# A change to a kernel

A Trainium2 kernel in raw Bass. Each change is traced through the code before it is run; then its result is given, and at the end why.

## The inputs

From the reference program:

~~~python
kernel_name = 'mk_adj_resnorm_d4_adj_r2_d7a6da'
~~~

The reference program's inputs, by name, type and shape:

~~~text
x: float32 [128, 64, 256]
adj: float32 [128, 64, 64]
nodemask: bool [128, 64]
L0_gnn_W_qkv: float32 [256, 1536]
L0_gnn_W_out: float32 [512, 256]
L0_gnn_b_out: float32 [256]
L1_gnn_W: float32 [256, 512]
L2_gnn_W1: float32 [512, 256]
L2_gnn_b1: float32 [512]
L2_gnn_gamma: float32 [512]
L2_gnn_beta: float32 [512]
L2_gnn_W2: float32 [256, 512]
L2_gnn_b2: float32 [256]
L3_gnn_Wqk: float32 [256, 256]
L3_gnn_bqk: float32 [256]
L3_gnn_Wl: float32 [256, 256]
L3_gnn_bl: float32 [256]
L3_gnn_Wr: float32 [256, 256]
L3_gnn_Wd: float32 [256, 1]
L3_gnn_bd: float32 [256]
~~~

## The kernel

This version passes the check below. Parts that the changes do not touch are left out, as marked.

~~~python
from contextlib import ExitStack
import concourse.bass as bass
from concourse import mybir
ALU = mybir.AluOpType
ACT = mybir.ActivationFunctionType
AX = mybir.AxisListType
F32 = mybir.dt.float32
F32R = mybir.dt.float32r
BF16 = mybir.dt.bfloat16
U8 = mybir.dt.uint8
P = 128
N = 64
D = 256
B = 128
H = 8
DH = 64
HID = 512
T = 4
GRP = B * N // (T * P)
TOK = T * P
C = D // P
HP = H // 2
HC = HID // P
NBIAS = HID + 3 * D
EPS_LN = 1e-5
MIX = 0.33
BIG = 2.0 ** 120
SCHEDULE = [
# ... lines 29 to 44 left out
FILLS = {"graph_a": ["ht"], "graph_b": ["cnt"], "graph_c": ["sym"], "graph_m": ["meanT"], "graph_d": ["gT"],
# ... lines 46 to 48 left out
BANK = {}
PER_BANK = [0] * 8
# ... lines 51 to 62 left out
BEFORE = {}
# ... lines 64 to 66 left out
READ_OUT = {
# ... lines 68 to 73 left out
PER = {
# ... lines 75 to 85 left out
    "spread_hi": 2, "spread_lo": 2, "relu_ready": 4, "stats_h": 4, "mv_h": 4, "var_h": 4, "rstd_h": 4, "h_ready": 4,
    "hT_hi": 4, "hT_lo": 4, "down_ready": 2,
    "sum2_ready": 2, "stats2": 4, "mv2": 4, "var2": 2, "rstd2": 2, "x3_ready": 2,
    "z_ready": 2, "gate_ready": 2, "xg_ready": 2, "turn3_hi": 2, "turn3_lo": 2, "qk_tanh": 2, "qk_hi": 2,
    "qk_lo": 2,
    "sim_ready": 1, "simsum": 1, "simeps": 1, "simrec": 1, "s_ready": 1, "sT_ready": 1, "agg3_hi": 2, "agg3_lo": 2,
    "sum3_ready": 2, "stats3": 4, "mv3": 4, "var3": 2, "rstd3": 2, "x4_ready": 2,
}
def graph_layers(nc, x, x_t, adj, adj_row0, mask_rows, wqkv, w_out, b_out, w_mean_t, w1_t, b1, gamma_c, beta_c, w2_t, b2,
                 wqk_t, bqk_c, wl_t, bl, wr_t, wd_r, bd_r, ident_c, ones3_c, mrow_c, out):
    with ExitStack() as ctx:
        def sb(name, shape, dt=F32):
            return ctx.enter_context(nc.sbuf_tensor(name, shape, dt))
        def split(name, shape):
            return [sb(name + "_hi", shape, F32R), sb(name + "_lo", shape, F32R)]
        def part(pair, *at):
            return [p[at] for p in pair]
        wq = split("wq", [P, C, H * DH])
        wk = split("wk", [P, C, H * DH])
        wv = split("wv", [P, C, H * DH])
        wo = split("wo", [P, HP, D])
        wm = split("wm", [P, 2 * C, D])
        w1 = split("w1", [P, C, HID])
        w2 = split("w2", [P, HC, D])
        wqk = split("wqk", [P, C, D])
        wlr = split("wlr", [P, 2 * C, D])
# ... lines 112 to 117 left out
        bout = sb("bout", [P, D])
        wd = sb("wd", [P, D])
        bd = sb("bd", [P, D])
        gam = sb("gam", [P, HC])
        bet = sb("bet", [P, HC])
        bqk = sb("bqk", [P, C])
# ... lines 124 to 139 left out
        prob = sb("prob", [P, T, HP, 2, N])
# ... lines 141 to 144 left out
        pT = sb("pT", [P, 2, HP, P])
# ... lines 146 to 151 left out
        meanA = sb("meanA", [P, T, P])
        meanT = sb("meanT", [P, T, P])
        hT0 = sb("hT0", [P, T, P])
        bhT = sb("bhT", [P, T, P])
# ... lines 156 to 164 left out
        hT = split("hT", [P, HC, TOK])
        x1T = part(hT, slice(None), slice(0, C))
        aggT = part(hT, slice(None), slice(C, 2 * C))
        qkT = x1T
        agg3 = aggT
        spT = split("spT", [P, C, TOK])
        xgT = spT
        r = sb("r", [P, T, HID])
        qkraw = r[:, 0:C, :]
        yw = sb("yw", [P, T, D])
        gate = r[:, C:2 * C, :].rearrange("p a (b d) -> p (a b) d", d=D)
        xg = yw
# ... lines 177 to 187 left out
        rstd = [sb(f"rstd{i}", [P, T]) for i in range(5)]
        def lent(ap, n, m):
            return ap.rearrange("p (c n) -> p c n", n=m)[:, 0:n, :]
        def flat(ap):
            return ap.rearrange("p t n -> p (t n)")
        probf = prob[:, :, :, :, :].rearrange("p t h e n -> p (t h e n)")
        raw_q, raw_k, raw_v = r[:, 0:2, :], r[:, 2:4, :], lent(flat(xl[1][:, :, :]), C, HID)
        raw_o, raw_m, raw_1 = xl[2][:, :, :], yw[:, :, :], lent(flat(xl[0][:, :, :]), C, HID)
        raw_2 = lent(probf[:, 0:HC * D], HC, D)
        raw_lr = lent(pT[:, :, :, :].rearrange("p t a n -> p (t a n)"), HC, D)
        raw_qk = lent(flat(hT0[:, :, :]), C, D)
        biasrow = probf[0:1, HC * D:HC * D + HID + 2 * D]
        trow = flat(meanT[0:1, :, :])[:, 0:D]
        rem = [flat(gmat[0:1, :, :]), flat(gT[0:1, :, :])]
        bank = [ctx.enter_context(nc.psum_tensor(f"bank{i}", [P, 512], F32)) for i in range(8)]
        SEM = {n: ctx.enter_context(nc.semaphore(n)) for n in PER}
        full = [ctx.enter_context(nc.semaphore(f"bank{i}_full")) for i in range(8)]
        weights_in = ctx.enter_context(nc.semaphore("weights_in"))
        qkv_in = ctx.enter_context(nc.semaphore("qkv_in"))
        bias_in = ctx.enter_context(nc.semaphore("bias_in"))
        t_full = ctx.enter_context(nc.semaphore("t_full"))
        t_ready = ctx.enter_context(nc.semaphore("t_ready"))
        bias_ready = ctx.enter_context(nc.semaphore("bias_ready"))
        weights_ready = ctx.enter_context(nc.semaphore("weights_ready"))
        early_in = ctx.enter_context(nc.semaphore("early_in"))
        zero_ready = ctx.enter_context(nc.semaphore("zero_ready"))
        parted = ctx.enter_context(nc.semaphore("parted"))
        setup_dve = ctx.enter_context(nc.semaphore("setup_dve"))
        def count(sem, g, k, back=0):
            n = g * PER[sem] + (k - back * PER[sem])
            return (zero_ready, 4) if isinstance(n, int) and n <= 0 else (SEM[sem], n)
        def apart(eng, g):
            if not isinstance(g, int):
                eng.sem_inc(parted, 1)
        def unit(k):
            return prob[:, k - k % 2:k - k % 2 + 2, :, k % 2, :]
        def rows_of(ap):
            return ap.rearrange("p t h n -> p (t h) n")
        def bank_of(fill, i):
            return bank[BANK[(fill, i)][0]]
        def filled(fill, i, g, back=0):
            b, c = BANK[(fill, i)]
            n = g * PER_BANK[b] + (c + 1 - back * PER_BANK[b])
            return (zero_ready, 4) if isinstance(n, int) and n <= 0 else (full[b], n)
        def emptied(fill, i, g):
            b, (f, j), back = BEFORE[(fill, i)]
            if f in ("s_even", "s_odd"):
                return count("shift_ready", g, 2 * j + 1 + (f == "s_odd"), back)
            return count(READ_OUT[f], g, j + 1, back)
        def now_full(ins, fill, i):
            ins.then_inc(full[BANK[(fill, i)][0]], 1)
# ... lines 239 to 247 left out
        def run(steps, n, a, b, c):
            group = {"N": n, "A": a, "B": b, "C": c}
            for stream, name, i in SCHEDULE:
                if group[stream] is not None and name in steps:
                    steps[name](group[stream], i)
# ... lines 253 to 260 left out
        def _(sp):
            sp.dma_start(mcst[:, :], mrow_c).then_inc(early_in, 16)
            sp.dma_start(ident[:, :], ident_c).then_inc(early_in, 16)
            sp.dma_start(onesf[:, :], ones3_c).then_inc(early_in, 16)
            wqkv_v = wqkv.rearrange("(c k) (h i d) -> i c k h d", k=P, h=H, i=3)
            def load(n, a, b):
                if n is not None:
                    sp.wait_ge(*count("xT_lo", n, 2, 1))
                    for c in range(C):
                        sp.dma_start(xTin[:, c, :], xT_g[n][:, c, :]).then_inc(SEM["xT_in"], 16)
                if a is not None:
                    sp.wait_ge(*count("mask_rows", a, 2, 1))
                    apart(sp, a)
                    sp.dma_start(masks[:, :], mask_g[a]).then_inc(SEM["mask_in"], 16)
                    sp.wait_ge(*count("mix_sum", a, 1, 1))
                    sp.dma_start(adjA[:, :, :], adj_g[a]).then_inc(SEM["adjA_in"], 16)
                    sp.wait_ge(*count("sum0_ready", a, 2, 1))
                    sp.dma_start(xin[:, :, :], x_g[a]).then_inc(SEM["x_in"], 16)
                if b is not None:
                    sp.wait_ge(*count("meanA_ready", b, 1, 1))
                    sp.wait_ge(*count("sim_ready", b, 1, 1))
                    if isinstance(b, int) and b == 0:
                        sp.wait_ge(zero_ready, 1)
                    for h in range(2):
                        sp.dma_start(adjB[h * N:(h + 1) * N, :, h * N:(h + 1) * N],
                                     adj_h[b, h]).then_inc(SEM["adjB_in"], 16)
            def store(b):
                for i in range(2):
                    sp.wait_ge(*count("x4_ready", b, i + 1))
                    sp.dma_start(out_g[b][:, 2 * i:2 * i + 2, :], xl[3][:, 2 * i:2 * i + 2, :]).then_inc(SEM["out_done"], 16)
            load(0, None, None)
            for i, w in enumerate((raw_q, raw_k, raw_v)):
                for c in range(C):
                    sp.dma_start(w[:, c, :].rearrange("p (h d) -> p h d", h=H), wqkv_v[i, c]).then_inc(qkv_in, 16)
            for dst, src in ((raw_2, w2_t), (raw_o, w_out), (raw_m, w_mean_t), (raw_1, w1_t), (raw_qk, wqk_t),
                             (raw_lr[:, 0:C, :], wl_t), (raw_lr[:, C:2 * C, :], wr_t)):
                sp.dma_start(dst, src.rearrange("(c k) n -> k c n", k=P)).then_inc(weights_in, 16)
            sp.dma_start(bqk[:, :], bqk_c).then_inc(weights_in, 16)
            sp.dma_start(row0[:, :], adj_row0).then_inc(weights_in, 16)
            load(1, 0, None)
            load(2, 1, 0)
            with sp.Fori(1, GRP - 2) as g:
                load(g + 2, g + 1, g)
                store(g - 1)
            load(None, GRP - 1, GRP - 2)
            store(GRP - 3)
            load(None, None, GRP - 1)
            store(GRP - 2)
            store(GRP - 1)
            sp.wait_ge(*count("out_done", GRP - 1, 32))
        @block.gpsimd
        def _(pool):
# ... lines 313 to 318 left out
            def bias_parts(src, lo, n):
                at = slice(lo, lo + n)
                first, second = rem[0][:, 0:n], rem[1][:, 0:n]
                before = split_steps[0]
                split_steps[0] += 6
                pool.tensor_copy(bias3[0:1, at], src).then_inc(bias_ready, 1)
                pool.wait_ge(bias_ready, before + 1)
                pool.tensor_tensor(first, src, bias3[0:1, at], ALU.subtract).then_inc(bias_ready, 1)
                pool.wait_ge(bias_ready, before + 2)
                pool.tensor_copy(bias3[32:33, at], first).then_inc(bias_ready, 1)
                pool.wait_ge(bias_ready, before + 3)
                pool.tensor_copy(second, bias3[32:33, at]).then_inc(bias_ready, 1)
                pool.wait_ge(bias_ready, before + 4)
                pool.tensor_tensor(second, first, second, ALU.subtract).then_inc(bias_ready, 1)
                pool.wait_ge(bias_ready, before + 5)
                pool.tensor_copy(bias3[64:65, at], second).then_inc(bias_ready, 1)
                pool.wait_ge(bias_ready, before + 6)
            pool.wait_ge(bias_in, 16 * 8)
            bias_parts(biasrow[:, 0:HID], 0, HID)
            bias_parts(biasrow[:, HID:HID + 2 * D], HID, 2 * D)
            def keys(g, i):
                if isinstance(g, int) and g == 0 and i == 1:
                    pool.wait_ge(t_ready, 1)
                    bias_parts(trow, HID + 2 * D, D)
            def residual(g, i):
                pool.wait_ge(*count("x_in", g, 16))
                pool.tensor_tensor(xin[:, :, :], xin[:, :, :],
                                   bout[:, :].rearrange("p (a d) -> p a d", a=1).broadcast_to([P, T, D]),
                                   ALU.add).then_inc(SEM["xb_ready"], 1)
            def inv_root(g, layer, name, lo, hi, k):
                pool.wait_ge(*count(f"mv{name}", g, hi))
                n = "_h" if layer == 4 else str(layer)
                apart(pool, g)
                pool.tensor_scalar(var[layer][:, lo:hi], mv[layer][:, lo:hi, 1], EPS_LN, None,
                                   ALU.add).then_inc(SEM[f"var{n}"], 1)
                pool.wait_ge(*count(f"var{n}", g, k + 1))
                pool.tensor_tensor(rstd[layer][:, lo:hi], var[layer][:, lo:hi], negh[:, lo:hi],
                                   ALU.pow).then_inc(SEM[f"rstd{n}"], 1)
            def graph_a(g, i):
                pool.wait_ge(*count("rdeg_ready", g, 1))
                pool.wait_ge(*count("adjB_in", g, 32))
                pool.wait_ge(*filled("meanT", 0, g, 1))
                pool.tensor_tensor(meanA[:, :, :], adjB[:, :, :],
                                   rdeg[:, :].rearrange("p (t a) -> p t a", a=1).broadcast_to([P, T, P]),
                                   ALU.mult).then_inc(SEM["meanA_ready"], 1)
            def graph_b(g, i):
                pool.wait_ge(*count("be_ready", g, 1))
                pool.wait_ge(*count("ht_ready", g, 1))
                pool.tensor_tensor(bhT[:, :, :], hT0[:, :, :],
                                   be[:, :].rearrange("p (t a) -> p t a", a=1).broadcast_to([P, T, P]),
                                   ALU.mult).then_inc(SEM["bht_ready"], 1)
            def gate_argument(g, i):
                pool.wait_ge(*filled("turn_h", HC - 1, g))
                pool.tensor_tensor(gate[:, :, :], wd[:, :].rearrange("p (a d) -> p a d", a=1).broadcast_to([P, T, D]),
                                   deg[:, :].rearrange("p (t a) -> p t a", a=1).broadcast_to([P, T, D]),
                                   ALU.mult).then_inc(SEM["z_ready"], 1)
                pool.wait_ge(*count("z_ready", g, 1))
                pool.tensor_tensor(gate[:, :, :], gate[:, :, :],
                                   bd[:, :].rearrange("p (a d) -> p a d", a=1).broadcast_to([P, T, D]),
                                   ALU.add).then_inc(SEM["z_ready"], 1)
            def split_low(g, i):
                for c in range(C):
                    pool.wait_ge(*count("xT_hi", g, c + 1))
                    pool.tensor_tensor(xT[1][:, c, :], xTin[:, c, :], xT[0][:, c, :].bitcast(F32),
                                       ALU.subtract).then_inc(SEM["xT_lo"], 1)
            steps = {
                "mask": residual, "k": keys, "graph_a": graph_a, "graph_b": graph_b, "gate": gate_argument, "split_low": split_low,
                "out0": lambda g, i: inv_root(g, 0, "0", 2 * i, 2 * i + 2, i),
                "mean": lambda g, i: inv_root(g, 1, "1", 2 * i, 2 * i + 2, i),
                "hyper": lambda g, i: inv_root(g, 2, "2", 2 * i, 2 * i + 2, i),
# ... lines 389 to 393 left out
        def _(act):
            def row(ap, n=P):
                return ap.rearrange("(a n) -> a n", a=1).broadcast_to([n, ap.shape[0]])
            act.dma_start(gam[:, :], gamma_c).then_inc(bias_in, 16)
            act.dma_start(bet[:, :], beta_c).then_inc(bias_in, 16)
            act.dma_start(biasrow[:, 0:HID], row(b1, 1)).then_inc(bias_in, 16)
            act.dma_start(biasrow[:, HID:HID + D], row(b2, 1)).then_inc(bias_in, 16)
            act.dma_start(biasrow[:, HID + D:HID + 2 * D], row(bl, 1)).then_inc(bias_in, 16)
            act.dma_start(bout[:, :], row(b_out)).then_inc(bias_in, 16)
            act.dma_start(wd[:, :], row(wd_r)).then_inc(bias_in, 16)
            act.dma_start(bd[:, :], row(bd_r)).then_inc(bias_in, 16)
            def split(g, i):
                for c in range(C):
                    act.wait_ge(*count("xT_in", g, 32))
                    act.wait_ge(*filled("v", T - 1, g, 1))
                    act.activation(xT[0][:, c, :], xTin[:, c, :], ACT.Copy).then_inc(SEM["xT_hi"], 1)
            def copy_out(g, fill, i, dst, ready, func=ACT.Copy, **kw):
                act.wait_ge(*filled(fill, i, g))
                src = bank_of(fill, i)
                act.activation(dst, src[:, :], func, **kw).then_inc(SEM[ready], 1)
            def mixmat(g, i):
                act.wait_ge(*count("adjA_in", g, 16))
                act.activation(expA[:, :, :], adjA[:, :, :], ACT.Exp, scale=-1.0).then_inc(SEM["expA_ready"], 1)
            def val(g, i):
                act.wait_ge(*filled("v", i, g))
                src = bank_of("v", i)[:, :].rearrange("n (p e d) -> n e p d", e=2, d=DH)
                for gr in range(2):
                    for e in range(2):
                        ins = act.activation(v[e * N:(e + 1) * N, i, gr, :, :], src[gr * N:(gr + 1) * N, e], ACT.Copy)
                ins.then_inc(SEM["v_ready"], 1)
            def shift(g, k):
                act.wait_ge(*count("shift_ready", g, k + 1))
                act.activation(rows_of(unit(k)), rows_of(unit(k)), ACT.Exp,
                               scale=float(DH) ** -0.5).then_inc(SEM["exp_ready"], 1)
            def pv(g, i):
                act.wait_ge(*filled("oT", i, g))
                src = bank_of("oT", i)
                ins = act.activation(oT[0][:, :, (i % 2) * P:(i % 2 + 1) * P],
                                     src[:, :].rearrange("p (a n) -> p a n", a=HP), ACT.Copy)
                ins.then_inc(SEM["oT_hi"], 1)
            def graph_a(g, i):
                act.wait_ge(*filled("ht", 0, g))
                src = bank_of("ht", 0)
                ins = act.activation(flat(hT0[:, :, :]), src[:, 0:T * P // 2].bitcast(BF16), ACT.Copy)
                ins.then_inc(SEM["ht_ready"], 1)
            def up(g, i):
                copy_out(g, "up", i, r[:, i, :], "relu_ready", ACT.Relu)
            def down(g, i):
                copy_out(g, "down", i, flat(yw[:, 2 * i:2 * i + 2, :]), "down_ready")
            def hyper(g, i):
                act.wait_ge(*count("z_ready", g, 2))
                act.activation(gate[:, 2 * i:2 * i + 2, :], gate[:, 2 * i:2 * i + 2, :], ACT.Tanh,
                               scale=0.5).then_inc(SEM["gate_ready"], 1)
            def qk(g, i):
                copy_out(g, "qk", i, qkraw[:, i, :], "qk_tanh", ACT.Tanh, scale=0.25, bias=bqk[:, i:i + 1])
            steps = {
                "split": split, "mixmat": mixmat, "v": val, "shift": shift, "pv": pv, "graph_a": graph_a, "up": up,
                "down": down, "hyper": hyper, "qk": qk,
# ... lines 452 to 466 left out
        def _(dve):
            done = [0]
            def setup(ins):
                done[0] += 1
                ins.then_inc(setup_dve, 1)
                dve.wait_ge(setup_dve, done[0])
# ... lines 473 to 475 left out
            done[0] = 2
            def split_weight(pair, src):
                setup(dve.tensor_copy(pair[0][:, :, :], src))
                dve.tensor_tensor(pair[1][:, :, :], src, pair[0][:, :, :].bitcast(F32),
                                  ALU.subtract).then_inc(weights_ready, 1)
            dve.wait_ge(qkv_in, 16 * 3 * C)
            split_weight(wq, raw_q)
            split_weight(wk, raw_k)
            split_weight(wv, raw_v)
            def other_weights():
                dve.wait_ge(weights_in, 16 * 9)
                dve.wait_ge(bias_in, 16 * 8)
                dve.wait_ge(t_full, 1)
                dve.tensor_copy(trow, bank[7][0:1, 0:D]).then_inc(t_ready, 1)
                for c in range(HC):
                    ins = dve.tensor_scalar(raw_2[:, c, :], raw_2[:, c, :], gam[:, c:c + 1], None, ALU.mult)
                setup(ins)
                setup(dve.tensor_scalar(raw_lr, raw_lr, 0.5, None, ALU.mult))
                setup(dve.tensor_scalar(bqk[:, :], bqk[:, :], 0.5, None, ALU.mult))
                for pair, src in ((wo, raw_o), (wm, raw_m), (w1, raw_1), (w2, raw_2), (wqk, raw_qk), (wlr, raw_lr)):
                    split_weight(pair, src)
            def wide(ap, n):
                return ap.rearrange("p (t a) -> p t a", a=1).broadcast_to([ap.shape[0], ap.shape[1], n])
            def low_part(g, fill, i, lo, hi, name):
                dve.wait_ge(*count(f"{name}_hi", g, i + 1))
                src = bank_of(fill, i)[:, :]
                if len(lo.shape) == 3:
                    src = src.rearrange("p (a n) -> p a n", a=lo.shape[1])
                dve.tensor_tensor(lo, src, hi.bitcast(F32), ALU.subtract).then_inc(SEM[f"{name}_lo"], 1)
            def low_chunk(pair, fill, name):
                return lambda g, i: low_part(g, fill, i, pair[1][:, i, :], pair[0][:, i, :], name)
            def pv(g, i):
                at = slice((i % 2) * P, (i % 2 + 1) * P)
                low_part(g, "oT", i, oT[1][:, :, at], oT[0][:, :, at], "oT")
            def keys(g, i):
                if isinstance(g, int) and g == 0 and i == 1:
                    other_weights()
            def norm(g, layer, src, lo, hi):
                n = "_h" if layer == 4 else str(layer)
                for t in range(lo, hi):
                    dve.bn_stats(stats[layer][:, t, :], src[:, t, :]).then_inc(SEM[f"stats{n}"], 1)
                for t in range(lo, hi):
                    dve.wait_ge(*count(f"stats{n}", g, t + 1))
                    apart(dve, g)
                    dve.bn_aggr(mv[layer][:, t, :], stats[layer][:, t, :]).then_inc(SEM[f"mv{n}"], 1)
            def scale(g, layer, x, lo, hi, ready, k):
                n = "_h" if layer == 4 else str(layer)
                dve.wait_ge(*count(f"rstd{n}", g, k + 1))
                for t in range(lo, hi):
                    ins = dve.tensor_scalar(x[:, t, :], x[:, t, :], mv[layer][:, t, 0:1],
                                            rstd[layer][:, t:t + 1], ALU.subtract, ALU.mult)
                ins.then_inc(SEM[ready], 1)
# ... lines 528 to 571 left out
            def out0(g, i):
                lo, hi = 2 * i, 2 * i + 2
                dve.wait_ge(*filled("out0", i, g))
                src = bank_of("out0", i)
                dve.wait_ge(*count("xb_ready", g, 1))
                ins = dve.tensor_tensor(flat(xl[0][:, lo:hi, :]), src[:, :], flat(xin[:, lo:hi, :]), ALU.add)
                ins.then_inc(SEM["sum0_ready"], 1)
                dve.wait_ge(*count("sum0_ready", g, i + 1))
                norm(g, 0, xl[0], lo, hi)
# ... lines 581 to 611 left out
            def mean(g, i):
                lo, hi = 2 * i, 2 * i + 2
                dve.wait_ge(*filled("mean", i, g))
                src = bank_of("mean", i)
                dve.wait_ge(*count("x1_ready", g, 2))
                dve.wait_ge(*count("out_done", g, 32, 1))
                ins = dve.scalar_tensor_tensor(out=flat(xl[1][:, lo:hi, :]), in0=src[:, :], scalar=0.0,
                                               in1=flat(xl[0][:, lo:hi, :]), op0=ALU.max, op1=ALU.add)
                ins.then_inc(SEM["sum1_ready"], 1)
                dve.wait_ge(*count("sum1_ready", g, i + 1))
                norm(g, 1, xl[1], lo, hi)
            def up(g, i):
                dve.wait_ge(*count("relu_ready", g, i + 1))
                norm(g, 4, r, i, i + 1)
                if i > 0:
                    scale(g, 4, r, i - 1, i, "h_ready", i - 1)
                if i == T - 1:
                    scale(g, 4, r, i, i + 1, "h_ready", i)
            def qk(g, i):
                dve.wait_ge(*count("qk_tanh", g, i + 1))
                dve.tensor_scalar(qkT[0][:, i, :], qkraw[:, i, :], 1.0, None, ALU.add).then_inc(SEM["qk_hi"], 1)
                dve.wait_ge(*count("qk_hi", g, i + 1))
                dve.scalar_tensor_tensor(out=qkT[1][:, i, :], in0=qkraw[:, i, :], scalar=1.0,
                                         in1=qkT[0][:, i, :].bitcast(F32), op0=ALU.add,
                                         op1=ALU.subtract).then_inc(SEM["qk_lo"], 1)
            def hyper(g, i):
                lo, hi = 2 * i, 2 * i + 2
                dve.wait_ge(*filled("hyper", i, g))
                src = bank_of("hyper", i)
                dve.wait_ge(*count("x2_ready", g, 2))
                ins = dve.scalar_tensor_tensor(out=flat(xl[2][:, lo:hi, :]), in0=flat(xl[1][:, lo:hi, :]), scalar=2.0,
                                               in1=src[:, :], op0=ALU.mult, op1=ALU.add)
                ins.then_inc(SEM["sum2_ready"], 1)
                dve.wait_ge(*count("sum2_ready", g, i + 1))
                norm(g, 2, xl[2], lo, hi)
# ... lines 647 to 654 left out
            def simi(g, i):
                dve.wait_ge(*filled("sim", 0, g))
                src = bank_of("sim", 0)
                dve.wait_ge(*count("adjB_in", g, 32))
                ins = dve.tensor_tensor(flat(sim[:, :, :]), src[:, :], flat(adjB[:, :, :]), ALU.mult)
                ins.then_inc(SEM["sim_ready"], 1)
                dve.wait_ge(*count("sim_ready", g, 1))
                dve.tensor_reduce(simsum[:, :], sim[:, :, :], AX.X, ALU.add).then_inc(SEM["simsum"], 1)
                dve.wait_ge(*count("simsum", g, 1))
                dve.tensor_scalar(simeps[:, :], simsum[:, :], 64e-6, None, ALU.add).then_inc(SEM["simeps"], 1)
                dve.wait_ge(*count("simeps", g, 1))
                dve.reciprocal(simrec[:, :], simeps[:, :]).then_inc(SEM["simrec"], 1)
                dve.wait_ge(*count("simrec", g, 1))
                dve.tensor_tensor(smat[:, :, :], sim[:, :, :], wide(simrec[:, :], P), ALU.mult).then_inc(SEM["s_ready"], 1)
            def out3(g, i):
                lo, hi = 2 * i, 2 * i + 2
# ... lines 671 to 675 left out
                dve.wait_ge(*count("sum3_ready", g, i + 1))
                norm(g, 3, xl[3], lo, hi)
            steps = {
                "mask": mask, "mixmat": mixmat, "k": keys, "shift": shift, "soft": soft, "pv": pv, "out0": out0,
                "graph_a": graph_a, "graph_b": graph_b, "graph_c": graph_c, "mean": mean, "up": up, "hyper": hyper,
                "qk": qk, "sim": simi, "out3": out3, "gated": gated,
                "scale0": lambda g, i: scale(g, 0, xl[0], 2 * i, 2 * i + 2, "x1_ready", i),
# ... lines 683 to 689 left out
        @block.tensor
        def _(pe):
            pe.wait_ge(setup_dve, 2)
            pe.wait_ge(weights_in, 16 * 9)
            pe.wait_ge(bias_in, 16 * 8)
            for c in range(HC):
                ins = pe.matmul(bank[7][0:1, 0:D], bet[:, c:c + 1], raw_2[:, c, :], start=(c == 0), stop=(c == HC - 1))
            ins.then_inc(t_full, 1)
            pe.wait_ge(weights_ready, 3)
            def product(out_ap, pairs, bias=None):
                if bias is not None:
                    pe.matmul(out_ap, ones3[0:96, :], bias3[:, bias[0]:bias[1]], start=True, stop=False)
                for j, (l, rr) in enumerate(pairs):
                    pe.matmul(out_ap, l[0], rr[0], start=(bias is None and j == 0), stop=False)
                    pe.matmul(out_ap, l[0], rr[1], start=False, stop=False)
                    ins = pe.matmul(out_ap, l[1], rr[0], start=False, stop=(j == len(pairs) - 1))
                return ins
            def tile_of(pair, c, t):
                return [x[:, c, t * P:(t + 1) * P] for x in pair]
            def chunk(pair, c, cols=slice(None)):
                return [x[:, c, cols] for x in pair]
            def mixmat(g, i):
                pe.wait_ge(*count("mask_rows", g, 2))
                pe.wait_ge(*emptied("mixmat", 0, g))
                dst = bank_of("mixmat", 0)
                apart(pe, g)
                for t in range(T):
                    ins = pe.matmul(dst[:, t * N:(t + 1) * N], mi[:, t, :], mj[:, t, :],
                                    start=True, stop=True)
                now_full(ins, "mixmat", 0)
            def proj(name, w, g, i):
                pe.wait_ge(*count("xT_lo", g, 2))
                pe.wait_ge(*emptied(name, i, g))
                dst = bank_of(name, i)
                now_full(product(dst[:, :], [(chunk(w, c, slice(i * P, (i + 1) * P)), chunk(xT, c)) for c in range(C)]), name, i)
            def val(g, i):
                pe.wait_ge(*emptied("v", i, g))
                dst = bank_of("v", i)
                now_full(product(dst[:, :], [(tile_of(xT, c, i), chunk(wv, c)) for c in range(C)]), "v", i)
            def score(g, i):
                if isinstance(g, int) and g == 0 and i == 0:
                    pe.wait_ge(weights_ready, 9)
                    pe.wait_ge(bias_ready, 18)
                pe.wait_ge(*count("q_ready", g, HP))
                pe.wait_ge(*count("k_ready", g, HP))
                pe.wait_ge(*emptied("s_odd", i, g))
                dst = [bank_of("s_even", i), bank_of("s_odd", i)]
                apart(pe, g)
                for e in range(2):
                    for k in range(2):
                        pe.matmul(dst[e][:, k * HP * N:(k + 1) * HP * N], mi[:, 2 * i + k, :],
                                  mj[:, 2 * i + k:2 * i + k + 1, :].broadcast_to([4, HP, N]),
                                  start=(k == 0), stop=False, skip_group_check=True)
                ins = None
                for k in range(2):
                    for p in range(HP):
                        for gr in range(2):
                            for e in range(2):
                                tok = slice((2 * i + k) * P + gr * N, (2 * i + k) * P + (gr + 1) * N)
                                col = (k * HP + p) * N
                                ins0, ins = ins, pe.matmul(dst[e][gr * N:(gr + 1) * N, col:col + N],
                                                qT[e * DH:(e + 1) * DH, p, tok], kT[e * DH:(e + 1) * DH, p, tok],
                                                start=False, stop=(k == 1 and p == HP - 1), skip_group_check=True)
                now_full(ins0, "s_even", i)
                now_full(ins, "s_odd", i)
# ... lines 755 to 762 left out
            def pv(g, i):
                pe.wait_ge(*count("pT_ready", g, i + 1))
                pe.wait_ge(*count("v_ready", g, i + 1))
                pe.wait_ge(*emptied("oT", i, g))
                dst = bank_of("oT", i)
                apart(pe, g)
                for p in range(HP):
                    for gr in range(2):
                        for e in range(2):
                            rows = slice(e * N, (e + 1) * N)
                            ins = pe.matmul(dst[rows, p * P + gr * N:p * P + (gr + 1) * N], v[rows, i, gr, p, :],
                                            pT[rows, i % 2, p, gr * N:(gr + 1) * N], start=True, stop=True,
                                            skip_group_check=True)
                now_full(ins, "oT", i)
            def two_tiles(name, i, pairs_of, bias=None):
                dst = bank_of(name, i)
                for k in range(2):
                    ins = product(dst[:, k * D:(k + 1) * D], pairs_of(2 * i + k), bias)
                now_full(ins, name, i)
            def out0(g, i):
                pe.wait_ge(*count("oT_lo", g, 2 * i + 2))
                pe.wait_ge(*emptied("out0", i, g))
                two_tiles("out0", i, lambda t: [(tile_of(oT, p, t % 2), chunk(wo, p)) for p in range(HP)])
            def turned(name, g, i, src, ready, n):
# ... lines 787 to 791 left out
                now_full(ins, name, i)
            def graph_a(g, i):
                pe.wait_ge(*count("edge_ready", g, 1))
                pe.wait_ge(*emptied("ht", 0, g))
# ... lines 796 to 830 left out
            def gathered(name, g, i, src, mat):
                pe.wait_ge(*emptied(name, i, g))
                dst = bank_of(name, i)
                for t in range(T):
                    ins = pe.matmul(dst[:, t * P:(t + 1) * P], src[:, t, i * P:(i + 1) * P], mat[:, t, :],
                                    start=True, stop=True)
                now_full(ins, name, i)
            def agg(g, i):
                pe.wait_ge(*count("meanT_ready", g, 1))
                gathered("agg", g, i, xl[0], meanT)
            def mean(g, i):
                pe.wait_ge(*count("turn1_lo", g, 2))
                pe.wait_ge(*count("agg_lo", g, 2))
                two_tiles("mean", i, lambda t: [(tile_of(x1T, c, t), chunk(wm, c)) for c in range(C)]
                          + [(tile_of(aggT, c, t), chunk(wm, C + c)) for c in range(C)])
            def spread(g, i):
                pe.wait_ge(*count("x2_ready", g, 2))
                pe.wait_ge(*count("gT_ready", g, 1))
                gathered("spread", g, i, xl[1], gT)
            def up(g, i):
                pe.wait_ge(*count("spread_lo", g, 2))
                pe.wait_ge(*emptied("up", i, g))
                dst = bank_of("up", i)
                now_full(product(dst[:, :], [(tile_of(spT, c, i), chunk(w1, c)) for c in range(C)], (0, HID)), "up", i)
            def down(g, i):
                pe.wait_ge(*count("hT_lo", g, HC))
                pe.wait_ge(*emptied("down", i, g))
                two_tiles("down", i, lambda t: [(tile_of(hT, c, t), chunk(w2, c)) for c in range(HC)],
                          (HID + 2 * D, NBIAS))
            def hyper(g, i):
                pe.wait_ge(*count("down_ready", g, i + 1))
                pe.wait_ge(*emptied("hyper", i, g))
                dst = bank_of("hyper", i)
                for k in range(2):
                    half = dst[:, k * D:(k + 1) * D]
                    pe.matmul(half, ones3[0:96, :], bias3[:, HID:HID + D], start=True, stop=False)
                    ins = pe.matmul(half, gT[:, 2 * i + k, :], yw[:, 2 * i + k, :], start=False, stop=True)
                now_full(ins, "hyper", i)
            def qk(g, i):
                pe.wait_ge(*count("turn3_lo", g, 2))
                pe.wait_ge(*emptied("qk", i, g))
                dst = bank_of("qk", i)
                now_full(product(dst[:, :], [(chunk(wqk, c, slice(i * P, (i + 1) * P)), chunk(xgT, c)) for c in range(C)]), "qk", i)
            def simi(g, i):
                pe.wait_ge(*count("qk_lo", g, 2))
                pe.wait_ge(*emptied("sim", 0, g))
                dst = bank_of("sim", 0)
                for t in range(T):
                    ins = product(dst[:, t * P:(t + 1) * P], [(tile_of(qkT, c, t), tile_of(qkT, c, t)) for c in range(C)])
                now_full(ins, "sim", 0)
            def turn_s(g, i):
                pe.wait_ge(*count("s_ready", g, 1))
                pe.wait_ge(*emptied("turn_s", 0, g))
                dst = bank_of("turn_s", 0)
                for t in range(T):
                    ins = pe.transpose(dst[:, t * P:(t + 1) * P], smat[:, t, :], ident[:, :])
                now_full(ins, "turn_s", 0)
            def agg3_(g, i):
                pe.wait_ge(*count("sT_ready", g, 1))
                gathered("agg3", g, i, xg, sT)
            def out3(g, i):
                pe.wait_ge(*count("agg3_lo", g, 2))
                pe.wait_ge(*emptied("out3", i, g))
                two_tiles("out3", i, lambda t: [(tile_of(agg3, c, t), chunk(wlr, c)) for c in range(C)]
                          + [(tile_of(xgT, c, t), chunk(wlr, C + c)) for c in range(C)], (HID + D, HID + 2 * D))
# ... lines 896 to 907 left out
def kernel(**inputs):
# ... lines 909 to 936 left out
    for name, arr in arrays.items():
        arr = _np.ascontiguousarray(arr)
        maps[f"in_{name}"] = arr
        args.append(nc.dram_tensor(f"in_{name}", arr.shape, _mybir.dt.from_np(arr.dtype), kind="ExternalInput").ap())
    out = nc.dram_tensor("out_x", (B, N, D), F32, kind="ExternalOutput").ap()
# ... lines 942 to 945 left out
~~~

## The check

Each version is built for the chip and then run in the instruction-level simulator with its race detector on. The run must end, and the outputs must be finite and agree with the reference within bounds. A version can fail by a data race, a semaphore race, a deadlock, NaN or inf, wrong values, a read of memory that it has not written, or a refusal by the build. The simulator fills memory that was never written with NaN and refuses most reads of bytes that still belong to an earlier tile.

## Change 1, to the kernel above

~~~diff
--- before.py
+++ after.py
@@ -86,8 +86,7 @@
     "spread_hi": 2, "spread_lo": 2, "relu_ready": 4, "stats_h": 4, "mv_h": 4, "var_h": 4, "rstd_h": 4, "h_ready": 4,
     "hT_hi": 4, "hT_lo": 4, "down_ready": 2,
     "sum2_ready": 2, "stats2": 4, "mv2": 4, "var2": 2, "rstd2": 2, "x3_ready": 2,
-    "z_ready": 2, "gate_ready": 2, "xg_ready": 2, "turn3_hi": 2, "turn3_lo": 2, "qk_tanh": 2, "qk_hi": 2,
-    "qk_lo": 2,
+    "z_ready": 2, "gate_ready": 2, "xg_ready": 2, "turn3_hi": 2, "turn3_lo": 2, "qk_tanh": 2, "qk_ready": 2,
     "sim_ready": 1, "simsum": 1, "simeps": 1, "simrec": 1, "s_ready": 1, "sT_ready": 1, "agg3_hi": 2, "agg3_lo": 2,
     "sum3_ready": 2, "stats3": 4, "mv3": 4, "var3": 2, "rstd3": 2, "x4_ready": 2,
 }
@@ -165,12 +164,11 @@
         hT = split("hT", [P, HC, TOK])
         x1T = part(hT, slice(None), slice(0, C))
         aggT = part(hT, slice(None), slice(C, 2 * C))
-        qkT = x1T
         agg3 = aggT
         spT = split("spT", [P, C, TOK])
         xgT = spT
         r = sb("r", [P, T, HID])
-        qkraw = r[:, 0:C, :]
+        qkT = r[:, 0:C, :]
         yw = sb("yw", [P, T, D])
         gate = r[:, C:2 * C, :].rearrange("p a (b d) -> p (a b) d", d=D)
         xg = yw
@@ -190,20 +188,18 @@
             return ap.rearrange("p (c n) -> p c n", n=m)[:, 0:n, :]
         def flat(ap):
             return ap.rearrange("p t n -> p (t n)")
-        probf = prob[:, :, :, :, :].rearrange("p t h e n -> p (t h e n)")
         raw_q, raw_k, raw_v = r[:, 0:2, :], r[:, 2:4, :], lent(flat(xl[1][:, :, :]), C, HID)
         raw_o, raw_m, raw_1 = xl[2][:, :, :], yw[:, :, :], lent(flat(xl[0][:, :, :]), C, HID)
-        raw_2 = lent(probf[:, 0:HC * D], HC, D)
-        raw_lr = lent(pT[:, :, :, :].rearrange("p t a n -> p (t a n)"), HC, D)
+        raw_2, raw_lr = lent(flat(raw_q), HC, D), lent(flat(raw_k), HC, D)
         raw_qk = lent(flat(hT0[:, :, :]), C, D)
-        biasrow = probf[0:1, HC * D:HC * D + HID + 2 * D]
+        b1row, b2row = flat(bhT[0:1, :, :]), flat(meanA[0:1, :, :])
         trow = flat(meanT[0:1, :, :])[:, 0:D]
         rem = [flat(gmat[0:1, :, :]), flat(gT[0:1, :, :])]
         bank = [ctx.enter_context(nc.psum_tensor(f"bank{i}", [P, 512], F32)) for i in range(8)]
         SEM = {n: ctx.enter_context(nc.semaphore(n)) for n in PER}
         full = [ctx.enter_context(nc.semaphore(f"bank{i}_full")) for i in range(8)]
         weights_in = ctx.enter_context(nc.semaphore("weights_in"))
-        qkv_in = ctx.enter_context(nc.semaphore("qkv_in"))
+        qkv_in = [ctx.enter_context(nc.semaphore(f"{n}_weights_in")) for n in "qkv"]
         bias_in = ctx.enter_context(nc.semaphore("bias_in"))
         t_full = ctx.enter_context(nc.semaphore("t_full"))
         t_ready = ctx.enter_context(nc.semaphore("t_ready"))
@@ -289,12 +285,20 @@
                     sp.wait_ge(*count("x4_ready", b, i + 1))
                     sp.dma_start(out_g[b][:, 2 * i:2 * i + 2, :], xl[3][:, 2 * i:2 * i + 2, :]).then_inc(SEM["out_done"], 16)
             load(0, None, None)
+            def matrix(dst, src):
+                sp.dma_start(dst, src.rearrange("(c k) n -> k c n", k=P)).then_inc(weights_in, 16)
             for i, w in enumerate((raw_q, raw_k, raw_v)):
                 for c in range(C):
-                    sp.dma_start(w[:, c, :].rearrange("p (h d) -> p h d", h=H), wqkv_v[i, c]).then_inc(qkv_in, 16)
-            for dst, src in ((raw_2, w2_t), (raw_o, w_out), (raw_m, w_mean_t), (raw_1, w1_t), (raw_qk, wqk_t),
-                             (raw_lr[:, 0:C, :], wl_t), (raw_lr[:, C:2 * C, :], wr_t)):
-                sp.dma_start(dst, src.rearrange("(c k) n -> k c n", k=P)).then_inc(weights_in, 16)
+                    sp.dma_start(w[:, c, :].rearrange("p (h d) -> p h d", h=H), wqkv_v[i, c]).then_inc(qkv_in[i], 16)
+            matrix(raw_o, w_out)
+            matrix(raw_1, w1_t)
+            sp.wait_ge(weights_ready, 1)
+            matrix(raw_2, w2_t)
+            matrix(raw_m, w_mean_t)
+            matrix(raw_qk, wqk_t)
+            sp.wait_ge(weights_ready, 2)
+            matrix(raw_lr[:, 0:C, :], wl_t)
+            matrix(raw_lr[:, C:2 * C, :], wr_t)
             sp.dma_start(bqk[:, :], bqk_c).then_inc(weights_in, 16)
             sp.dma_start(row0[:, :], adj_row0).then_inc(weights_in, 16)
             load(1, 0, None)
@@ -333,14 +337,17 @@
                 pool.wait_ge(bias_ready, before + 5)
                 pool.tensor_copy(bias3[64:65, at], second).then_inc(bias_ready, 1)
                 pool.wait_ge(bias_ready, before + 6)
-            pool.wait_ge(bias_in, 16 * 8)
-            bias_parts(biasrow[:, 0:HID], 0, HID)
-            bias_parts(biasrow[:, HID:HID + 2 * D], HID, 2 * D)
-            def keys(g, i):
-                if isinstance(g, int) and g == 0 and i == 1:
+            def biases(g, i):
+                if isinstance(g, int) and g == 0 and i == 0:
+                    pool.wait_ge(bias_in, 16 * 8)
+                    bias_parts(b1row, 0, HID)
+                    bias_parts(b2row, HID, 2 * D)
+                if isinstance(g, int) and g == 0 and i == 3:
                     pool.wait_ge(t_ready, 1)
                     bias_parts(trow, HID + 2 * D, D)
             def residual(g, i):
+                if isinstance(g, int) and g == 0:
+                    pool.wait_ge(bias_in, 16 * 8)
                 pool.wait_ge(*count("x_in", g, 16))
                 pool.tensor_tensor(xin[:, :, :], xin[:, :, :],
                                    bout[:, :].rearrange("p (a d) -> p a d", a=1).broadcast_to([P, T, D]),
@@ -382,7 +389,7 @@
                     pool.tensor_tensor(xT[1][:, c, :], xTin[:, c, :], xT[0][:, c, :].bitcast(F32),
                                        ALU.subtract).then_inc(SEM["xT_lo"], 1)
             steps = {
-                "mask": residual, "k": keys, "graph_a": graph_a, "graph_b": graph_b, "gate": gate_argument, "split_low": split_low,
+                "mask": residual, "pv": biases, "graph_a": graph_a, "graph_b": graph_b, "gate": gate_argument, "split_low": split_low,
                 "out0": lambda g, i: inv_root(g, 0, "0", 2 * i, 2 * i + 2, i),
                 "mean": lambda g, i: inv_root(g, 1, "1", 2 * i, 2 * i + 2, i),
                 "hyper": lambda g, i: inv_root(g, 2, "2", 2 * i, 2 * i + 2, i),
@@ -396,9 +403,9 @@
                 return ap.rearrange("(a n) -> a n", a=1).broadcast_to([n, ap.shape[0]])
             act.dma_start(gam[:, :], gamma_c).then_inc(bias_in, 16)
             act.dma_start(bet[:, :], beta_c).then_inc(bias_in, 16)
-            act.dma_start(biasrow[:, 0:HID], row(b1, 1)).then_inc(bias_in, 16)
-            act.dma_start(biasrow[:, HID:HID + D], row(b2, 1)).then_inc(bias_in, 16)
-            act.dma_start(biasrow[:, HID + D:HID + 2 * D], row(bl, 1)).then_inc(bias_in, 16)
+            act.dma_start(b1row, row(b1, 1)).then_inc(bias_in, 16)
+            act.dma_start(b2row[:, 0:D], row(b2, 1)).then_inc(bias_in, 16)
+            act.dma_start(b2row[:, D:2 * D], row(bl, 1)).then_inc(bias_in, 16)
             act.dma_start(bout[:, :], row(b_out)).then_inc(bias_in, 16)
             act.dma_start(wd[:, :], row(wd_r)).then_inc(bias_in, 16)
             act.dma_start(bd[:, :], row(bd_r)).then_inc(bias_in, 16)
@@ -445,7 +452,7 @@
                 act.activation(gate[:, 2 * i:2 * i + 2, :], gate[:, 2 * i:2 * i + 2, :], ACT.Tanh,
                                scale=0.5).then_inc(SEM["gate_ready"], 1)
             def qk(g, i):
-                copy_out(g, "qk", i, qkraw[:, i, :], "qk_tanh", ACT.Tanh, scale=0.25, bias=bqk[:, i:i + 1])
+                copy_out(g, "qk", i, qkT[:, i, :], "qk_tanh", ACT.Tanh, scale=0.25, bias=bqk[:, i:i + 1])
             steps = {
                 "split": split, "mixmat": mixmat, "v": val, "shift": shift, "pv": pv, "graph_a": graph_a, "up": up,
                 "down": down, "hyper": hyper, "qk": qk,
@@ -478,22 +485,9 @@
                 setup(dve.tensor_copy(pair[0][:, :, :], src))
                 dve.tensor_tensor(pair[1][:, :, :], src, pair[0][:, :, :].bitcast(F32),
                                   ALU.subtract).then_inc(weights_ready, 1)
-            dve.wait_ge(qkv_in, 16 * 3 * C)
-            split_weight(wq, raw_q)
-            split_weight(wk, raw_k)
-            split_weight(wv, raw_v)
-            def other_weights():
-                dve.wait_ge(weights_in, 16 * 9)
-                dve.wait_ge(bias_in, 16 * 8)
-                dve.wait_ge(t_full, 1)
-                dve.tensor_copy(trow, bank[7][0:1, 0:D]).then_inc(t_ready, 1)
-                for c in range(HC):
-                    ins = dve.tensor_scalar(raw_2[:, c, :], raw_2[:, c, :], gam[:, c:c + 1], None, ALU.mult)
-                setup(ins)
-                setup(dve.tensor_scalar(raw_lr, raw_lr, 0.5, None, ALU.mult))
-                setup(dve.tensor_scalar(bqk[:, :], bqk[:, :], 0.5, None, ALU.mult))
-                for pair, src in ((wo, raw_o), (wm, raw_m), (w1, raw_1), (w2, raw_2), (wqk, raw_qk), (wlr, raw_lr)):
-                    split_weight(pair, src)
+            for k, (pair, src) in enumerate(((wq, raw_q), (wk, raw_k), (wv, raw_v))):
+                dve.wait_ge(qkv_in[k], 16 * C)
+                split_weight(pair, src)
             def wide(ap, n):
                 return ap.rearrange("p (t a) -> p t a", a=1).broadcast_to([ap.shape[0], ap.shape[1], n])
             def low_part(g, fill, i, lo, hi, name):
@@ -504,12 +498,31 @@
                 dve.tensor_tensor(lo, src, hi.bitcast(F32), ALU.subtract).then_inc(SEM[f"{name}_lo"], 1)
             def low_chunk(pair, fill, name):
                 return lambda g, i: low_part(g, fill, i, pair[1][:, i, :], pair[0][:, i, :], name)
+            def other_weights(i):
+                if i == 0:
+                    dve.wait_ge(weights_in, 16 * 9)
+                    split_weight(wo, raw_o)
+                    split_weight(w1, raw_1)
+                if i == 1:
+                    split_weight(wm, raw_m)
+                    split_weight(wqk, raw_qk)
+                if i == 2:
+                    setup(dve.tensor_scalar(raw_lr, raw_lr, 0.5, None, ALU.mult))
+                    setup(dve.tensor_scalar(bqk[:, :], bqk[:, :], 0.5, None, ALU.mult))
+                    split_weight(wlr, raw_lr)
+                if i == 3:
+                    dve.wait_ge(bias_in, 16 * 8)
+                    dve.wait_ge(t_full, 1)
+                    dve.tensor_copy(trow, bank[7][0:1, 0:D]).then_inc(t_ready, 1)
+                    for c in range(HC):
+                        ins = dve.tensor_scalar(raw_2[:, c, :], raw_2[:, c, :], gam[:, c:c + 1], None, ALU.mult)
+                    setup(ins)
+                    split_weight(w2, raw_2)
             def pv(g, i):
+                if isinstance(g, int) and g == 0:
+                    other_weights(i)
                 at = slice((i % 2) * P, (i % 2 + 1) * P)
                 low_part(g, "oT", i, oT[1][:, :, at], oT[0][:, :, at], "oT")
-            def keys(g, i):
-                if isinstance(g, int) and g == 0 and i == 1:
-                    other_weights()
             def norm(g, layer, src, lo, hi):
                 n = "_h" if layer == 4 else str(layer)
                 for t in range(lo, hi):
@@ -629,11 +642,7 @@
                     scale(g, 4, r, i, i + 1, "h_ready", i)
             def qk(g, i):
                 dve.wait_ge(*count("qk_tanh", g, i + 1))
-                dve.tensor_scalar(qkT[0][:, i, :], qkraw[:, i, :], 1.0, None, ALU.add).then_inc(SEM["qk_hi"], 1)
-                dve.wait_ge(*count("qk_hi", g, i + 1))
-                dve.scalar_tensor_tensor(out=qkT[1][:, i, :], in0=qkraw[:, i, :], scalar=1.0,
-                                         in1=qkT[0][:, i, :].bitcast(F32), op0=ALU.add,
-                                         op1=ALU.subtract).then_inc(SEM["qk_lo"], 1)
+                dve.tensor_scalar(qkT[:, i, :], qkT[:, i, :], 1.0, None, ALU.add).then_inc(SEM["qk_ready"], 1)
             def hyper(g, i):
                 lo, hi = 2 * i, 2 * i + 2
                 dve.wait_ge(*filled("hyper", i, g))
@@ -676,7 +685,7 @@
                 dve.wait_ge(*count("sum3_ready", g, i + 1))
                 norm(g, 3, xl[3], lo, hi)
             steps = {
-                "mask": mask, "mixmat": mixmat, "k": keys, "shift": shift, "soft": soft, "pv": pv, "out0": out0,
+                "mask": mask, "mixmat": mixmat, "shift": shift, "soft": soft, "pv": pv, "out0": out0,
                 "graph_a": graph_a, "graph_b": graph_b, "graph_c": graph_c, "mean": mean, "up": up, "hyper": hyper,
                 "qk": qk, "sim": simi, "out3": out3, "gated": gated,
                 "scale0": lambda g, i: scale(g, 0, xl[0], 2 * i, 2 * i + 2, "x1_ready", i),
@@ -690,12 +699,6 @@
         @block.tensor
         def _(pe):
             pe.wait_ge(setup_dve, 2)
-            pe.wait_ge(weights_in, 16 * 9)
-            pe.wait_ge(bias_in, 16 * 8)
-            for c in range(HC):
-                ins = pe.matmul(bank[7][0:1, 0:D], bet[:, c:c + 1], raw_2[:, c, :], start=(c == 0), stop=(c == HC - 1))
-            ins.then_inc(t_full, 1)
-            pe.wait_ge(weights_ready, 3)
             def product(out_ap, pairs, bias=None):
                 if bias is not None:
                     pe.matmul(out_ap, ones3[0:96, :], bias3[:, bias[0]:bias[1]], start=True, stop=False)
@@ -717,19 +720,27 @@
                     ins = pe.matmul(dst[:, t * N:(t + 1) * N], mi[:, t, :], mj[:, t, :],
                                     start=True, stop=True)
                 now_full(ins, "mixmat", 0)
+            def beta_row():
+                pe.wait_ge(weights_in, 16 * 9)
+                pe.wait_ge(bias_in, 16 * 8)
+                for c in range(HC):
+                    ins = pe.matmul(bank[7][0:1, 0:D], bet[:, c:c + 1], raw_2[:, c, :], start=(c == 0),
+                                    stop=(c == HC - 1))
+                ins.then_inc(t_full, 1)
             def proj(name, w, g, i):
+                if isinstance(g, int) and g == 0 and i == 0:
+                    pe.wait_ge(weights_ready, 1 if name == "q" else 2)
                 pe.wait_ge(*count("xT_lo", g, 2))
                 pe.wait_ge(*emptied(name, i, g))
                 dst = bank_of(name, i)
                 now_full(product(dst[:, :], [(chunk(w, c, slice(i * P, (i + 1) * P)), chunk(xT, c)) for c in range(C)]), name, i)
             def val(g, i):
+                if isinstance(g, int) and g == 0 and i == 0:
+                    pe.wait_ge(weights_ready, 3)
                 pe.wait_ge(*emptied("v", i, g))
                 dst = bank_of("v", i)
                 now_full(product(dst[:, :], [(tile_of(xT, c, i), chunk(wv, c)) for c in range(C)]), "v", i)
             def score(g, i):
-                if isinstance(g, int) and g == 0 and i == 0:
-                    pe.wait_ge(weights_ready, 9)
-                    pe.wait_ge(bias_ready, 18)
                 pe.wait_ge(*count("q_ready", g, HP))
                 pe.wait_ge(*count("k_ready", g, HP))
                 pe.wait_ge(*emptied("s_odd", i, g))
@@ -780,6 +791,9 @@
                     ins = product(dst[:, k * D:(k + 1) * D], pairs_of(2 * i + k), bias)
                 now_full(ins, name, i)
             def out0(g, i):
+                if isinstance(g, int) and g == 0 and i == 0:
+                    beta_row()
+                    pe.wait_ge(weights_ready, 4)
                 pe.wait_ge(*count("oT_lo", g, 2 * i + 2))
                 pe.wait_ge(*emptied("out0", i, g))
                 two_tiles("out0", i, lambda t: [(tile_of(oT, p, t % 2), chunk(wo, p)) for p in range(HP)])
@@ -839,6 +853,9 @@
                 pe.wait_ge(*count("meanT_ready", g, 1))
                 gathered("agg", g, i, xl[0], meanT)
             def mean(g, i):
+                if isinstance(g, int) and g == 0 and i == 0:
+                    pe.wait_ge(weights_ready, 9)
+                    pe.wait_ge(bias_ready, 18)
                 pe.wait_ge(*count("turn1_lo", g, 2))
                 pe.wait_ge(*count("agg_lo", g, 2))
                 two_tiles("mean", i, lambda t: [(tile_of(x1T, c, t), chunk(wm, c)) for c in range(C)]
@@ -872,11 +889,13 @@
                 dst = bank_of("qk", i)
                 now_full(product(dst[:, :], [(chunk(wqk, c, slice(i * P, (i + 1) * P)), chunk(xgT, c)) for c in range(C)]), "qk", i)
             def simi(g, i):
-                pe.wait_ge(*count("qk_lo", g, 2))
+                pe.wait_ge(*count("qk_ready", g, 2))
                 pe.wait_ge(*emptied("sim", 0, g))
                 dst = bank_of("sim", 0)
                 for t in range(T):
-                    ins = product(dst[:, t * P:(t + 1) * P], [(tile_of(qkT, c, t), tile_of(qkT, c, t)) for c in range(C)])
+                    for c in range(C):
+                        tile = qkT[:, c, t * P:(t + 1) * P]
+                        ins = pe.matmul(dst[:, t * P:(t + 1) * P], tile, tile, start=(c == 0), stop=(c == C - 1))
                 now_full(ins, "sim", 0)
             def turn_s(g, i):
                 pe.wait_ge(*count("s_ready", g, 1))
~~~

### Trace

1. Inventory, in the diff's order.
- `PER`: `qk_hi` and `qk_lo` become `qk_ready` (2 per group).
- `qkT` moves from the split pair in `hT[:, 0:C]` to the F32 area `r[:, 0:C, :]`.
- `raw_2` and `raw_lr` move from `prob` and `pT` onto `raw_q` and `raw_k`. `b1row` and `b2row` take row 0 of `bhT` and `meanA`.
- `qkv_in` becomes three semaphores.
- SP loads the matrices in a new order, with waits on `weights_ready` 1 and 2.
- Pool's `bias_parts` calls move to `pv` 0 and 3. `residual` gains a `bias_in` wait.
- ACT's bias DMA targets and `qk` output are renamed.
- DVE's `other_weights` is spread over `pv` 0..3. `qk` becomes one in-place add.
- PE's start-up waits go. `beta_row` moves to `out0` 0, waits are spread over `proj`, `val`, `out0` and `mean`, and `simi` becomes plain F32 matmuls.

2. Shapes. `flat(raw_q)` is 2*512 = 1024 elements, cut as 4 x 256, which equals HC x D. `raw_lr` is the same size. `b1row` is 4*128 = 512 = HID. `b2row` is 512 = 2*D. No tensor is added and SBUF does not grow. Two semaphores go and three come.

3. Can the `raw_2` DMA overwrite q weights still being read? `split_weight(wq, raw_q)` copies hi, waits through `setup`, then its subtraction increments `weights_ready` to 1. SP has `sp.wait_ge(weights_ready, 1)` before `matrix(raw_2, w2_t)`, and 2 before both `raw_lr` loads. `raw_o` and `raw_1` use `xl[2]` and `xl[0]`, apart from `raw_v` in `xl[1]`. The overwrite is ordered.

4. DMA counts. `weights_in` gets o, 1, 2, m, qk, lr, lr, bqk, row0, nine times 16 = 144, and every wait is for the full 144. Each `qkv_in[k]` gets 2*16 = 32, and DVE waits `16 * C` = 32. The Trainium skill's DMA page warns that partial counts prove nothing; no partial count is used here. `bias_in` stays 8*16 = 128.

5. `weights_ready` order is q 1, k 2, v 3, o 4, w1 5, m 6, qk 7, lr 8, w2 9. PE waits 1 or 2 in `proj`, 3 in `val`, 4 in `out0`, and 9 in `mean`. Later consumers (`up`, `down`, `qk`, `out3`) follow `mean` of group 0. The counts match.

6. Could the new waits form a cycle? SP's wait for 2 needs only DVE's start-up and the q and k DMAs. PE `out0` 0 waits for value 4, made at DVE `pv` 0, which needs `weights_in` 144 and so only SP. DVE `pv` 3 waits `t_full`, made at PE `out0` 0. Is that PE step before PE `pv` 3? ACT `pv` 2 overwrites slot 0 of `oT` and waits only for `filled("oT", 2)`, so the passing code needs `out0` 0 ahead of `pv` 2 on PE. Pool `pv` 3 then waits `t_ready`, and PE `mean` waits `bias_ready` 18 = 3 calls * 6. All dependencies point to earlier or same-numbered steps, so no cycle appears.

7. Raw buffers now live longer.
- `raw_1` is in `xl[0]`. DVE reads it at `pv` 0, before its own `out0` write.
- `raw_m` (`yw`) and `raw_qk` (`hT0`) are read at DVE `pv` 1. ACT writes `hT0` after PE fills `ht`. PE `out0` 1 waits `oT_lo` 4, which comes after DVE `pv` 3; graph work of group 0 has `adjB` loaded only in `load(2, 1, 0)`, a round later.
- `raw_2` and `raw_lr` in `r` are overwritten by ACT `up`, fed by PE `up` after `mean` waited for 9.

8. `bhT` and `meanA` rows. Pool reads both in `biases(0, 0)`, and each `bias_parts` ends with a wait on its own last increment. Pool itself writes them later in `graph_b` and `graph_a`. The GpSimd page says consecutive instructions are no barrier across cores, but completion is waited on here. `trow` in `meanT` is read by Pool at `pv` 3; the transposed mean follows `meanA_ready`, from a later Pool step. The scratch rows in `gmat` and `gT` have writers in left-out lines; nothing printed shows an earlier write.

9. Is any bias operand used early? `residual` gained `pool.wait_ge(bias_in, 16 * 8)` before reading `bout`. `gam` is read after DVE's `bias_in` wait, `bet` after PE's. `bias3` is first used in `up`, after `bias_ready` 18. `bqk` is halved before value 8, and ACT reads it after PE's `qk` fill. `out0` passes no bias.

10. `beta_row`. It reads unscaled `raw_2`, and DVE scales by `gam` only after `t_full`. `bank[7]` is now written in the middle of group 0's attention. Could another fill hold bank 7 then, or overwrite it before DVE's `pv` 3 copy? `emptied` does not know this use. The `BANK` table and `SCHEDULE` are left out, so this cannot be settled. In the passing code PE could run q and k work while the DVE copy at `k` 1 was pending, a hint only that bank 7 lies outside those fills. The danger remains open but unproven.

11. The `qk` path. ACT writes tanh to `qkT[:, i, :]`, DVE waits `qk_tanh`, adds 1 in place and increments `qk_ready`; PE `simi` waits for 2 per group. Both operands are F32 in SBUF, legal for PE, with start at c = 0 and stop at c = 1. Dropping the hi/lo split loses no precision.

12. Who overwrites `r[:, 0:C]` after `simi` reads it? ACT `up` of the next group, after `filled("up")`. Previously `simi(g)` read `x1T`, which turn1 of g+1 rewrites, and `mean(g+1)` waits `turn1_lo` before `up(g+1)`. So the unchanged schedule already puts `simi(g)` before `up(g+1)`. Matmuls complete in program order by the tensor engine page, so `filled("up")` also covers the new read. The gate uses `r[:, C:2*C]`, which is disjoint.

13. Weighing. Counts, aliases and new waits close on printed lines. The riskiest new access is the mid-stream write of `bank[7][0:1, 0:D]`. `dve.wait_ge(t_full, 1)` orders its read; its exclusive hold on the bank rests on unseen tables. A data race there is the leading alternative, but the forecast is a pass.

Verdict before the run: it passes the check (chance of passing: 77 in 100).

### Result

The version passed the check.

## Why change 1 passed

A near version failed with a data race:

~~~text
RaceCondition: Single-core race (core 0)
READ(bout) without proper synchronization with prior op WRITE(bout) that updates bias_in to 96, but this READ only waited on bias_in >= 0. The prior op is SDMA packets on HWDGE queue of Activation (qActDynamicHW) engines 0,1,2,3,4,5,6,7,8,9,10,11,12,13,14,15 (#5 on engine 0).
Prior Instruction I-583 : ACT DMACopy out=[dt.float32@bout_set:[[256, 128], [1, 256]]] in=[dt.float32@in_b_out_set:[[0, 128], [1, 256]]] queue=qActDynamicHW mode=Copy oob_is_err=True cce_op=AluOpType.bypass single_packet=False ant_dge_precooked=True  update:S[bias_in]+=16
[cut]
~~~

From that version to this one:

~~~diff
--- before.py
+++ after.py
@@ -347,4 +347,6 @@
                     bias_parts(trow, HID + 2 * D, D)
             def residual(g, i):
+                if isinstance(g, int) and g == 0:
+                    pool.wait_ge(bias_in, 16 * 8)
                 pool.wait_ge(*count("x_in", g, 16))
                 pool.tensor_tensor(xin[:, :, :], xin[:, :, :],
~~~

The easiest place to break was the residual's read of `bout`. The old Pool block had `pool.wait_ge(bias_in, 16 * 8)` ahead of its step functions, and the change moves that wait into `biases`, which is registered under `pv`. `residual` is registered under `mask`, and its own wait, `count("x_in", g, 16)`, covers only SP's load of `xin`. `bout` is filled by ACT's queue through `bias_in`, so `x_in` says nothing about it.

This version adds `pool.wait_ge(bias_in, 16 * 8)` to `residual` for group 0. Later groups follow it on the same engine, and `bout` has no other printed writer.

The near version lacks only that line and its `if`. Its message names the read of `bout` against I-583, the sixth DMA on `bias_in` (6 * 16 = 96), with the reader having waited for `bias_in >= 0`.

The deciding rule is in the message: a read must be ordered after the DMA write. The Trainium skill's DMA page adds why the wait is for 128: with several DMAs sharing one semaphore, a partial count does not prove that a given transfer landed, while the full total does.

The trace in hindsight. Step 9 decided it: it names `pool.wait_ge(bias_in, 16 * 8)` as the wait before `bout` is read, the line whose absence failed the near version. Step 13 instead ranked the `bank[7]` write as riskiest.

Step 2 is false: "Two semaphores go and three come". Three go (`qk_hi`, `qk_lo`, `qkv_in`) and four come (`qk_ready` and three for q, k, v). Step 1 overstates with "PE's start-up waits go": `pe.wait_ge(setup_dve, 2)` stays, and only the waits on `weights_in`, `bias_in` and `weights_ready` leave the top of the block.

Steps 6, 7 and 12 rest partly on `SCHEDULE`, which is left out, and step 10 on `BANK` as well; its "hint" is a guess. Step 8 leaves the writers of `gmat` and `gT` open. The pass settles these doubts for the simulator, including the bank 7 use; nothing was run on a chip.

To carry over. When a start-up wait on a semaphore that several DMAs share is moved from the top of an engine's block into one step, list every later reader or writer on that engine of any buffer it covered, and check that each is still ordered behind a full-count wait.
